# Half-row input loads and a reordered prologue in the hand-synchronised preact conv kernel

A Trainium2 kernel in raw Bass, reviewed for correctness before it was run.

## The reference

~~~python
import numpy as np
import jax
import jax.numpy as jnp
def _softmax(x, axis=-1):
    return jax.nn.softmax(x, axis=axis)
def _gelu(x):
    return jax.nn.gelu(x, approximate=True)
def _silu(x):
    return jax.nn.silu(x)
def _sigmoid(x):
    return jax.nn.sigmoid(x)
def _layernorm(x, axis=-1, eps=1e-05):
    m = jnp.mean(x, axis=axis, keepdims=True)
    v = jnp.var(x, axis=axis, keepdims=True)
    return (x - m) / jnp.sqrt(v + eps)
def _scatter_add(tgt, idx, src, axis=0):
    return tgt.at[idx].add(src)
def _segment_sum(src, seg, n):
    return jax.ops.segment_sum(src, seg, n)
kernel_name = 'mk_conv_preact_d1_conv_nhwc128_r4_3df941'
def setup_inputs(seed: int=0):
    np.random.seed(seed)
    _w = jnp.asarray
    def _rec_inputs():
        import jax
        import jax.numpy as jnp
        _gk = jax.random.key(seed)
        x = -0.0003957 + 1 * jax.random.normal(jax.random.fold_in(_gk, 1), (32, 56, 56, 32), jnp.float32)
        return x
    x = _rec_inputs()
    def _L0_conv_setup():
        import jax, jax.numpy as jnp
        import numpy as np
        M_FILTERS = 5
        key = jax.random.key(seed)
        ks = jax.random.split(key, 5)
        X = jax.random.normal(ks[0], (32, 56, 56, 32), dtype=jnp.float32)
        W = jax.random.normal(ks[1], (3, 3, 32, 32), dtype=jnp.float32) * 0.1
        beta = jax.random.normal(ks[2], (3,), dtype=jnp.float32)
        v = jax.random.normal(ks[3], (3,), dtype=jnp.float32) * 0.1
        bias = jax.random.normal(ks[4], (3,), dtype=jnp.float32) * 0.1
        return {'X': X, 'W': W, 'beta': beta, 'v': v, 'bias': bias, 'stride': 1}
    _L0_conv_all = _L0_conv_setup()
    _L0_conv_in = {k: v for k, v in _L0_conv_all.items() if k in ('W', 'beta', 'v', 'bias')}
    del _L0_conv_all
    return {'x': x, 'L0_conv_W': _L0_conv_in['W'], 'L0_conv_beta': _L0_conv_in['beta'], 'L0_conv_v': _L0_conv_in['v'], 'L0_conv_bias': _L0_conv_in['bias']}
def reference(x, L0_conv_W, L0_conv_beta, L0_conv_v, L0_conv_bias):
    import jax
    import jax.numpy as jnp
    def _L0_conv_ref(X, W, beta, v, bias, stride):
        import jax, jax.numpy as jnp
        import numpy as np
        M_FILTERS = 5
        M = M_FILTERS
        N = beta.shape[0]
        mean = jnp.mean(W)
        std = jnp.sqrt(jnp.var(W))
        us = jnp.asarray([-1.0 + i * 2.0 / (M - 1) for i in range(M)], dtype=W.dtype)
        B = jnp.sign(W[None] - mean + us[:, None, None, None, None] * std)
        Bf = B.reshape(M, -1).T
        wf = W.reshape(-1)
        alpha = jnp.linalg.solve(Bf.T @ Bf, Bf.T @ wf)
        W_eff = jnp.einsum('m,mhwio->hwio', alpha, B)
        sum_alpha = jnp.sum(alpha)
        def conv(A):
            return jax.lax.conv_general_dilated(A, W_eff, window_strides=(stride, stride), padding='SAME', dimension_numbers=('NHWC', 'HWIO', 'NHWC'))
        out = jnp.zeros(conv(jnp.zeros_like(X)).shape, dtype=X.dtype)
        for n in range(N):
            An = jnp.sign(jnp.clip(X + v[n], 0.0, 1.0) - 0.5)
            out = out + beta[n] * (conv(An) + sum_alpha * bias[n])
        return out
    def _gn(v, G=32, eps=1e-05):
        B_, H_, W_, C_ = v.shape
        g = v.reshape(B_, H_, W_, G, C_ // G)
        m = jnp.mean(g, axis=(1, 2, 4), keepdims=True)
        s = jnp.var(g, axis=(1, 2, 4), keepdims=True)
        return ((g - m) / jnp.sqrt(s + eps)).reshape(v.shape)
    def _ln_c(v, eps=1e-06):
        m = jnp.mean(v, axis=-1, keepdims=True)
        s = jnp.var(v, axis=-1, keepdims=True)
        return (v - m) / jnp.sqrt(s + eps)
    def _ln_t(v, eps=1e-05):
        m = jnp.mean(v, axis=-1, keepdims=True)
        s = jnp.var(v, axis=-1, keepdims=True)
        return (v - m) / jnp.sqrt(s + eps)
    def _to_tokens(v):
        B_, H_, W_, C_ = v.shape
        return v.reshape(B_, H_ * W_, C_)
    def _from_tokens(t, like):
        return t.reshape(like.shape)
    x = x + _L0_conv_ref(_gn(x), L0_conv_W, L0_conv_beta, L0_conv_v, L0_conv_bias, 1)
    return x
_drawn_inputs = setup_inputs
def setup_inputs(seed=0):
    import zlib
    import numpy as np
    out = dict(_drawn_inputs(seed))
    spreads = {}
    factors = {'L0_conv_bias': 34.0}
    for name, (base, spread) in spreads.items():
        noise = np.random.default_rng([zlib.crc32(name.encode()), seed]).standard_normal(out[name].shape)
        drawn = base * np.exp(spread * noise) if base else spread * noise
        out[name] = jnp.asarray(drawn.astype(out[name].dtype))
    for name, factor in factors.items():
        out[name] = (out[name] * factor).astype(out[name].dtype)
    return out
~~~

## The kernel before

This version passed the check below.

~~~python
from contextlib import ExitStack
import concourse.bass as bass
from concourse import mybir
FP32 = mybir.dt.float32
FP16 = mybir.dt.float16
ALU = mybir.AluOpType
ACT = mybir.ActivationFunctionType
AX = mybir.AxisListType
IMAGES, H, W, C = 32, 56, 56, 32
TAPS = 3
N_ACT = 3
M_FIL = 5
PAIRS = IMAGES // 2
ROWS = 2 * H
G = 4
BLOCKS = W // G
POS = BLOCKS * ROWS
HP = H + 2
BLK = 2 * HP
CHUNKS = 4
CB = [4, 4, 4, 2]
CO = [4, 4, 4, 3]
BANK = 512
UNROLL = 4
AHEAD = 3
GRID = 2.0 ** 9
LO_SCALE = 2.0 ** 10
W_SCALE = 2.0 ** 10
ROUND = 1.5 * 2.0 ** 23
GN_EPS = 1e-5
GC = C // 2
GP = GC * (M_FIL + 1)
def preact_conv_kernel(nc, x, w, beta, v, bias, out):
    ctx = ExitStack()
    with ctx:
        def sb(name, shape, dt=FP32):
            return ctx.enter_context(nc.sbuf_tensor(name, shape, dt))
        def ps(name, shape):
            return ctx.enter_context(nc.psum_tensor(name, shape, FP32))
        def sem(name):
            return ctx.enter_context(nc.semaphore(name))
        x_nat = [sb(f"x_nat{i}", [ROWS, W * C]) for i in range(UNROLL)]
        y_nat = [sb(f"y_nat{i}", [ROWS, W * C]) for i in range(2)]
        x_ch = [sb(f"x_ch{i}", [128, 2, BLOCKS, H]) for i in range(2)]
        signs = [sb(f"signs{i}", [128, N_ACT, BLOCKS, 2, H], FP16) for i in range(2)]
        part1 = sb("part1", [128, POS], FP16)
        part2 = sb("part2", [128, POS], FP16)
        part3 = sb("part3", [128, POS], FP16)
        part4 = sb("part4", [128, POS], FP16)
        half_hi = sb("half_hi", [128, POS], FP16)
        s_even = [sb(f"s_even{i}", [128, 2, BLOCKS * BLK], FP16) for i in range(2)]
        s_odd = [sb(f"s_odd{i}", [128, 2, (BLOCKS + 1) * BLK], FP16) for i in range(2)]
        y_ch = [sb(f"y_ch{i}", [128, 4 * ROWS]) for i in range(2)]
        raw_stats = [sb(f"raw_stats{i}", [128, 2, 2, 6]) for i in range(2)]
        lane_stats = [sb(f"lane_stats{i}", [128, 2, 3]) for i in range(2)]
        spread_stats = [sb(f"spread_stats{i}", [128, G, 6]) for i in range(2)]
        moments = [sb(f"moments{i}", [128, 2, 2]) for i in range(2)]
        var_eps = sb("var_eps", [128, 2])
        root = sb("root", [128, 2])
        inv_root = sb("inv_root", [128, 2])
        twice_dev = sb("twice_dev", [128, 2])
        neg_thr = [sb(f"neg_thr{i}", [128, N_ACT, 2]) for i in range(2)]
        ident = sb("ident", [128, 128])
        own_group = sb("own_group", [128, G])
        same_ch = sb("same_ch", [128, G, C])
        same_ch_row = sb("same_ch_row", [128, C])
        wait_carrier = sb("wait_carrier", [128, 2, 2])
        opening = sb("opening", [128, 8])
        ones = sb("ones", [128, 128])
        eps_col = sb("eps_col", [128, 1])
        params = sb("params", [128, 3, N_ACT])
        magn = sb("magn", [128, N_ACT])
        pick = sb("pick", [128, 2, N_ACT])
        order = sb("order", [128, 2, N_ACT])
        tmp = sb("tmp", [128, 9, N_ACT])
        ratio_hi = sb("ratio_hi", [128, 2])
        ratio_lo = sb("ratio_lo", [128, 2])
        w_raw = sb("w_raw", [128, TAPS, 2, C])
        filt = sb("filt", [128, TAPS, 2, C, M_FIL + 1])
        gram_prod = sb("gram_prod", [GP, M_FIL + 1, GC])
        w_stat = sb("w_stat", [128, 16])
        w_bias = sb("w_bias", [128, M_FIL])
        gram_lane = sb("gram_lane", [GP, M_FIL + 1])
        gram_spread = sb("gram_spread", [GP, M_FIL, M_FIL + 1])
        own_filter = sb("own_filter", [GP, M_FIL])
        same_col = sb("same_col", [GP, GC])
        gram = sb("gram", [128, M_FIL, M_FIL + 1])
        outer = sb("outer", [128, M_FIL, M_FIL + 1])
        neg_row = sb("neg_row", [128, M_FIL, M_FIL + 1])
        alpha = sb("alpha", [128, M_FIL])
        inv = sb("inv", [128, M_FIL])
        size = sb("size", [128, 3])
        w_eff = sb("w_eff", [128, TAPS, 2, C])
        w_mm = sb("w_mm", [128, 3, TAPS, 2, C], FP16)
        y_scale = sb("y_scale", [128, 1])
        y_const = sb("y_const", [128, 1])
        x_ps = [ps(f"x_ps{i}", [128, BANK]) for i in range(2)]
        conv_ps = [ps(f"conv_ps{i}", [128, BANK]) for i in range(2)]
        y_ps = [ps(f"y_ps{i}", [128, BANK]) for i in range(2)]
        stat_ps = ps("stat_ps", [128, BANK])
        w_ps = ps("w_ps", [128, BANK])
        x_loaded = [sem(f"x_loaded{i}") for i in range(UNROLL)]
        x_transposed = sem("x_transposed")
        x_copied = [sem(f"x_copied{i}") for i in range(2)]
        lanes_ready = sem("lanes_ready")
        gathered = sem("gathered")
        moments_ready = sem("moments_ready")
        root_ready = sem("root_ready")
        thr_ready = sem("thr_ready")
        signed = sem("signed")
        hi_made, lo_made = sem("hi_made"), sem("lo_made")
        shifted_hi = [sem(f"shifted_hi{i}") for i in range(2)]
        shifted_lo = [sem(f"shifted_lo{i}") for i in range(2)]
        conv_done = sem("conv_done")
        y_scaled = [sem(f"y_scaled{i}") for i in range(2)]
        y_transposed = sem("y_transposed")
        y_added = [sem(f"y_added{i}") for i in range(2)]
        y_stored = [sem(f"y_stored{i}") for i in range(2)]
        ident_zero, ident_ready = sem("ident_zero"), sem("ident_ready")
        same_ch_ready = sem("same_ch_ready")
        pads_ready = sem("pads_ready")
        ratios_ready = sem("ratios_ready")
        params_loaded = sem("params_loaded")
        bias_loaded = sem("bias_loaded")
        w_loaded = sem("w_loaded")
        consts_ready = sem("consts_ready")
        w_lane_stats = sem("w_lane_stats")
        w_summed = sem("w_summed")
        w_var_ready = sem("w_var_ready")
        w_root_ready = sem("w_root_ready")
        w_bias_ready = sem("w_bias_ready")
        w_signed = sem("w_signed")
        w_copied = sem("w_copied")
        corners_zero = sem("corners_zero")
        gram_made = sem("gram_made")
        gram_lanes = sem("gram_lanes")
        gram_summed = sem("gram_summed")
        w_ready = sem("w_ready")
        out_terms_ready = sem("out_terms_ready")
        vec = sem("vec")
        lo_parts = sem("lo_parts")
        x_pairs = x.rearrange("(n a) h w c -> n (a h) (w c)", a=2)
        out_pairs = out.rearrange("(n a) h w c -> n (a h) (w c)", a=2)
        OPEN = 1
        def place(j, k, depth):
            return k % depth, (UNROLL // depth) * j + k // depth
        def stages(k0):
            return dict(load=k0 + UNROLL < PAIRS and k0 >= 0, bring=k0 + AHEAD < PAIRS,
                        stats=0 <= k0 + 2 < PAIRS, weigh=0 <= k0 + 1 < PAIRS, conv=k0 >= 0)
        HALF = C * 31
        LOOP = 3
        FULL = dict(load=True, bring=True, stats=True, weigh=True, conv=True)
        def main_steps(eng, step):
            with eng.Fori(0, LOOP) as j:
                for k in range(UNROLL):
                    step(j, k, **FULL)
            for k in range(UNROLL):
                step(LOOP, k, **stages(UNROLL * LOOP + k))
        def load_filter(eng, o):
            eng.dma_start(w_raw[C * o:C * (o + TAPS), :, o, :], w.rearrange("a k i o -> (k i) a o"))\
                .then_inc(w_loaded, 16)
        block = ctx.enter_context(nc.Block())
        @block.sync
        def _(sp):
            load_filter(sp, 0)
            for k in range(UNROLL):
                sp.dma_start(x_nat[k][:], x_pairs[k]).then_inc(x_loaded[k], 16)
            sp.dma_start(params[:, 2, :], bias.partition_broadcast(128)).then_inc(bias_loaded, 16)
            def step(j, k, load, bring, stats, weigh, conv):
                if weigh:
                    b, uses = place(j, k + 1, 2)
                    for part, made, shifted in ((0, hi_made, shifted_hi), (1, lo_made, shifted_lo)):
                        sp.wait_ge(made, 4 * j + k + 2)
                        sp.dma_start(s_odd[b][0:64, part, BLK:], s_even[b][64:128, part, :])\
                            .then_inc(shifted[b], 16)
                        sp.dma_start(s_odd[b][64:128, part, 0:BLOCKS * BLK], s_even[b][0:64, part, :])\
                            .then_inc(shifted[b], 16)
                if conv:
                    b, uses = place(j, k, 2)
                    sp.wait_ge(y_added[1], OPEN + 2 * (4 * j + k) + 1)
                    sp.dma_start(out_pairs[4 * j + k][:, 0:HALF], y_nat[b][:, 0:HALF]).then_inc(y_stored[b], 16)
                    sp.wait_ge(y_added[1], OPEN + 2 * (4 * j + k + 1))
                    if load:
                        s, _ = place(j, k, UNROLL)
                        sp.dma_start(x_nat[s][:], x_pairs[4 * j + k + UNROLL]).then_inc(x_loaded[s], 16)
                    sp.dma_start(out_pairs[4 * j + k][:, HALF:], y_nat[b][:, HALF:]).then_inc(y_stored[b], 16)
            step(0, -1, **stages(-1))
            main_steps(sp, step)
            for b in range(2):
                sp.wait_ge(y_stored[b], 16 * (OPEN + PAIRS))
        @block.gpsimd
        def _(pool):
            for i, p in enumerate((beta, v)):
                pool.dma_start(params[:, i, :], p.partition_broadcast(128)).then_inc(params_loaded, 16)
            pool.memset(ident[:], 0.0).then_inc(ident_zero, 1)
            pool.wait_ge(ident_zero, 1)
            pool.affine_select(out=ident[:], in_=ident[:], compare_op=ALU.not_equal, fill=1.0, base=0,
                               pattern=[[-1, 128]], channel_multiplier=1).then_inc(ident_ready, 1)
            for i, (s, n) in enumerate([(conv_done, 1), (y_transposed, 1), (y_scaled[0], 1), (y_scaled[1], 1),
                                        (y_added[0], 1), (y_added[1], 1), (y_stored[0], 16), (y_stored[1], 16)]):
                pool.memset(opening[:, i:i + 1], 0.0).then_inc(s, n)
            for b in range(2):
                edge = s_even[b][:].rearrange("p s (r h) -> p (s r) h", h=HP)
                pool.memset(edge[:, :, 0], 0.0).then_inc(pads_ready, 1)
                pool.memset(edge[:, :, HP - 1], 0.0).then_inc(pads_ready, 1)
                pool.memset(s_odd[b][:, :, 0:BLK], 0.0).then_inc(pads_ready, 1)
                pool.memset(s_odd[b][:, :, BLOCKS * BLK:], 0.0).then_inc(pads_ready, 1)
            pool.wait_ge(w_loaded, 32)
            pool.tensor_copy(filt[0:96, :, 0, :, M_FIL], w_raw[0:96, :, 0, :]).then_inc(w_copied, 1)
            pool.wait_ge(w_copied, 1)
            pool.wait_ge(w_signed, M_FIL)
            pool.memset(filt[0:C, :, 1, :, 0:M_FIL], 0.0).then_inc(corners_zero, 1)
            pool.memset(filt[3 * C:4 * C, :, 0, :, 0:M_FIL], 0.0).then_inc(corners_zero, 1)
            pool.wait_ge(corners_zero, 2)
            pool.wait_ge(ratios_ready, 1)
            def step(j, k, load, bring, stats, weigh, conv):
                if not weigh:
                    return
                r = 4 * j + k + 1
                b, _ = place(j, k + 1, 2)
                if conv:
                    pool.wait_ge(lo_made, r)
                    pool.wait_ge(conv_done, OPEN + CHUNKS * (r - 1))
                else:
                    pool.wait_ge(pads_ready, 8)
                for n, part in ((1, part3), (2, part4)):
                    pool.wait_ge(signed, 6 * r + 2 * n)
                    pool.tensor_tensor(wait_carrier[:, n - 1, :], ratio_lo[:], ratio_lo[:], ALU.add)
                    pool.tensor_scalar(part[:], signs[b][:, n].rearrange("p i a h -> p (i a h)"),
                                       ratio_lo[:, n - 1:n], 1.0, ALU.mult, ALU.mult).then_inc(lo_parts, 1)
                pool.wait_ge(lo_parts, 2 * (r + 1))
                pool.tensor_tensor(s_even[b][:, 1, :].rearrange("p (r h) -> p r h", h=HP)[:, :, 1:1 + H],
                                   part3[:].rearrange("p (r h) -> p r h", h=H),
                                   part4[:].rearrange("p (r h) -> p r h", h=H), ALU.add).then_inc(lo_made, 1)
            step(0, -1, **stages(-1))
            main_steps(pool, step)
        @block.scalar
        def _(act):
            load_filter(act, 1)
            def copy_in(j, k, c):
                q = k + AHEAD
                b, _ = place(j, q, 2)
                if c == 0 and not (isinstance(j, int) and 4 * j + q < 2):
                    act.wait_ge(signed, 6 * (4 * j + q - 1))
                act.wait_ge(x_transposed, CHUNKS * (4 * j + q) + c + 1)
                n = CB[c]
                act.activation(x_ch[b][:, :, 4 * c:4 * c + n, :].rearrange("p a i h -> p i a h"),
                               x_ps[c % 2][:, 0:n * ROWS].rearrange("p (i a h) -> p i a h", a=2, h=H),
                               ACT.Copy).then_inc(x_copied[c % 2], 1)
            def sign(j, k, n, a):
                b, _ = place(j, k, 2)
                act.activation(signs[b][:, n, :, a, :], x_ch[b][:, a], ACT.Sign,
                               bias=neg_thr[b][:, n, a:a + 1]).then_inc(signed, 1)
            def take_root(j, k):
                b, _ = place(j, k + 2, 2)
                act.wait_ge(moments_ready, 2 * (4 * j + k + 3))
                act.activation(root[:], moments[b][:, :, 1], ACT.Sqrt, bias=eps_col[:]).then_inc(root_ready, 1)
            def scale_out(j, k, c):
                b = c % 2
                act.wait_ge(conv_done, OPEN + CHUNKS * (4 * j + k) + c + 1)
                act.wait_ge(y_transposed, OPEN + CHUNKS * (4 * j + k) + c - 1 if c else
                            OPEN + CHUNKS * (4 * j + k))
                n = CB[c] * ROWS
                if CO[c] > CB[c]:
                    act.activation(y_ch[b][0:C, n:n + ROWS], conv_ps[b][0:C, n:n + ROWS], ACT.Copy,
                                   scale=y_scale[0:C, :])
                act.activation(y_ch[b][:, 0:n], conv_ps[b][:, 0:n], ACT.Copy,
                               scale=y_scale[:]).then_inc(y_scaled[b], 1)
            def step(j, k, load, bring, stats, weigh, conv):
                if weigh:
                    sign(j, k + 1, 2, 1)
                    sign(j, k + 1, 0, 0)
                if conv:
                    scale_out(j, k, 0)
                if weigh:
                    sign(j, k + 1, 0, 1)
                if conv:
                    scale_out(j, k, 1)
                if stats:
                    take_root(j, k)
                if bring:
                    copy_in(j, k, 0)
                if stats:
                    act.wait_ge(thr_ready, 3 * (4 * j + k + 3))
                    if not (isinstance(j, int) and 4 * j + k < 0):
                        act.wait_ge(hi_made, 4 * j + k + 1)
                        act.wait_ge(lo_made, 4 * j + k + 1)
                    sign(j, k + 2, 1, 0)
                if conv:
                    scale_out(j, k, 2)
                if bring:
                    copy_in(j, k, 1)
                if stats:
                    sign(j, k + 2, 1, 1)
                if conv:
                    scale_out(j, k, 3)
                if bring:
                    copy_in(j, k, 2)
                    copy_in(j, k, 3)
                if stats:
                    sign(j, k + 2, 2, 0)
            act.wait_ge(w_var_ready, 1)
            act.activation(w_stat[:, 5:6], w_stat[:, 4:5], ACT.Sqrt).then_inc(w_root_ready, 1)
            for c in range(CHUNKS):
                copy_in(0, -3, c)
            act.wait_ge(w_bias_ready, M_FIL)
            for m in range(M_FIL):
                act.activation(filt[:, :, :, :, m], w_raw[:], ACT.Sign, bias=w_bias[:, m:m + 1]).then_inc(w_signed, 1)
            copy_in(0, -2, 0)
            copy_in(0, -2, 1)
            act.wait_ge(consts_ready, 1)
            take_root(0, -2)
            copy_in(0, -2, 2)
            copy_in(0, -2, 3)
            act.wait_ge(thr_ready, 3)
            for n, a in ((1, 0), (1, 1), (2, 0), (2, 1), (0, 0), (0, 1)):
                sign(0, 0, n, a)
            take_root(0, -1)
            for c in range(CHUNKS):
                copy_in(0, -1, c)
            act.wait_ge(thr_ready, 6)
            for n, a in ((1, 0), (1, 1), (2, 0)):
                sign(0, 1, n, a)
            act.wait_ge(out_terms_ready, 1)
            main_steps(act, step)
        @block.vector
        def _(dve):
            done = {"n": 0, "base": 0}
            def mark(ins):
                ins.then_inc(vec, 1)
                done["n"] += 1
            def count():
                return done["n"]
            def settle(n=None):
                dve.wait_ge(vec, done["base"] + (done["n"] if n is None else n))
            def link(ins):
                mark(ins)
                settle()
            tt, ts, stt = nc.vector.tensor_tensor, nc.vector.tensor_scalar, nc.vector.scalar_tensor_tensor
            nc.vector.memset(w_raw[0:C, :, 1, :], 0.0)
            nc.vector.memset(w_raw[3 * C:4 * C, :, 0, :], 0.0)
            for i in range(2):
                mark(nc.vector.memset(lane_stats[i][:], 1.0))
            nc.vector.memset(ones[:], 1.0)
            nc.vector.memset(eps_col[:], GN_EPS).then_inc(consts_ready, 1)
            def masks():
                dve.wait_ge(ident_ready, 1)
                mark(nc.vector.reduce_sum(own_group[:], ident[:].rearrange("p (g c) -> p g c", g=G), axis=AX.X))
                mark(nc.vector.reduce_sum(same_ch_row[:], ident[:].rearrange("p (g c) -> p c g", g=G), axis=AX.X))
                n = count()
                col = ident[0:GP, 0:GP].rearrange("p (c m) -> p m c", c=GC)
                mark(nc.vector.reduce_sum(own_filter[:], col[:, 0:M_FIL], axis=AX.X))
                mark(nc.vector.reduce_sum(same_col[:], col.rearrange("p m c -> p c m"), axis=AX.X))
                settle(n)
                nc.vector.tensor_copy(same_ch[:], same_ch_row[:].unsqueeze(1).broadcast_to([128, G, C]))\
                    .then_inc(same_ch_ready, 1)
            def filter_lanes():
                dve.wait_ge(w_loaded, 32)
                link(nc.vector.bn_stats(w_stat[0:96, 6:12], w_raw[0:96, :, 0, :]))
                link(nc.vector.bn_aggr(w_stat[0:96, 0:2], w_stat[0:96, 6:12]))
                link(tt(w_stat[0:96, 2:3], w_stat[0:96, 0:1], w_stat[0:96, 0:1], ALU.mult))
                tt(w_stat[0:96, 1:2], w_stat[0:96, 1:2], w_stat[0:96, 2:3], ALU.add).then_inc(w_lane_stats, 1)
            def filter_var():
                dve.wait_ge(w_summed, 1)
                link(ts(w_stat[:, 12:14], w_ps[:, 0:2], 1.0 / 96, None, ALU.mult))
                link(tt(w_stat[:, 3:4], w_stat[:, 12:13], w_stat[:, 12:13], ALU.mult))
                tt(w_stat[:, 4:5], w_stat[:, 13:14], w_stat[:, 3:4], ALU.subtract).then_inc(w_var_ready, 1)
            def filter_bias():
                dve.wait_ge(w_root_ready, 1)
                dve.wait_ge(w_var_ready, 1)
                link(nc.vector.reciprocal(w_stat[:, 14:15], w_stat[:, 5:6]))
                link(tt(w_stat[:, 14:15], w_stat[:, 14:15], w_stat[:, 4:5], ALU.mult))
                link(tt(w_stat[:, 15:16], w_stat[:, 14:15], w_stat[:, 5:6], ALU.add))
                for m in range(M_FIL):
                    u = -1.0 + m * 2.0 / (M_FIL - 1)
                    stt(w_bias[:, m:m + 1], w_stat[:, 15:16], 0.5 * u, w_stat[:, 12:13],
                        ALU.mult, ALU.subtract).then_inc(w_bias_ready, 1)
            def order_beta():
                link(stt(magn[:], params[:, 0, :], -1.0, params[:, 0, :], ALU.mult, ALU.max))
                mark(nc.vector.tensor_copy(tmp[:, 1, :], params[:, 0, :]))
                mark(ts(tmp[:, 2, :], params[:, 1, :], 0.5, 0.5, ALU.subtract, ALU.mult))
                mark(tt(tmp[:, 0, 1:2], magn[:, 1:2], magn[:, 2:3], ALU.is_ge))
                link(tt(tmp[:, 0, 0:1], magn[:, 1:2], magn[:, 2:3], ALU.max))
                link(tt(pick[:, 0, 0:1], magn[:, 0:1], tmp[:, 0, 0:1], ALU.is_ge))
                link(ts(pick[:, 1, 0:1], pick[:, 0, 0:1], -1.0, 1.0, ALU.mult, ALU.add))
                link(tt(pick[:, 0, 1:2], tmp[:, 0, 1:2], pick[:, 1, 0:1], ALU.mult))
                link(tt(pick[:, 0, 2:3], pick[:, 1, 0:1], pick[:, 0, 1:2], ALU.subtract))
                link(ts(pick[:, 1, 1:3], pick[:, 0, 1:3], -1.0, 1.0, ALU.mult, ALU.add))
                src = tmp[:, 1:3, :]
                mark(tt(tmp[:, 3:5, :], src, pick[:, 0:1, :].broadcast_to([128, 2, N_ACT]), ALU.mult))
                mark(tt(tmp[:, 5:7, 0:2], src[:, :, 1:3], pick[:, 1:2, 1:3].broadcast_to([128, 2, 2]), ALU.mult))
                link(tt(tmp[:, 7:9, 0:2], src[:, :, 0:1].broadcast_to([128, 2, 2]),
                        pick[:, 0:1, 1:3].broadcast_to([128, 2, 2]), ALU.mult))
                mark(nc.vector.reduce_sum(order[:, :, 0], tmp[:, 3:5, :], axis=AX.X))
                link(tt(order[:, :, 1:3], tmp[:, 5:7, 0:2], tmp[:, 7:9, 0:2], ALU.add))
            def split_ratios():
                link(ts(tmp[:, 5, 0:1], order[:, 0, 0:1], 0.0, None, ALU.is_equal))
                link(tt(tmp[:, 5, 1:2], tmp[:, 5, 0:1], order[:, 0, 0:1], ALU.add))
                link(nc.vector.reciprocal(tmp[:, 5, 2:3], tmp[:, 5, 1:2]))
                link(ts(tmp[:, 6, 0:2], order[:, 0, 1:3], tmp[:, 5, 2:3], None, ALU.mult))
                link(ts(tmp[:, 7, 0:2], tmp[:, 6, 0:2], GRID, ROUND, ALU.mult, ALU.add))
                link(ts(ratio_hi[:], tmp[:, 7, 0:2], ROUND, 1.0 / GRID, ALU.subtract, ALU.mult))
                link(tt(tmp[:, 3, 0:2], tmp[:, 6, 0:2], ratio_hi[:], ALU.subtract))
                ts(ratio_lo[:], tmp[:, 3, 0:2], LO_SCALE, None, ALU.mult).then_inc(ratios_ready, 1)
            def filter_gram():
                dve.wait_ge(gram_made, 1)
                link(tt(gram_prod[:], w_ps[0:GP, 0:GP].rearrange("p (c m) -> p m c", c=GC),
                        same_col[:].unsqueeze(1).broadcast_to([GP, M_FIL + 1, GC]), ALU.mult))
                link(nc.vector.reduce_sum(gram_lane[:], gram_prod[:], axis=AX.X))
                tt(gram_spread[:], own_filter[:].unsqueeze(2).broadcast_to([GP, M_FIL, M_FIL + 1]),
                   gram_lane[:].unsqueeze(1).broadcast_to([GP, M_FIL, M_FIL + 1]), ALU.mult).then_inc(gram_lanes, 1)
            def eliminate(m):
                g = gram[:]
                r = M_FIL - 1 - m
                mark(nc.vector.reciprocal(inv[:, m:m + 1], g[:, m, m:m + 1]))
                if r:
                    link(tt(outer[:, m + 1:, m + 1:], g[:, m, m + 1:M_FIL].unsqueeze(2).broadcast_to([128, r, r + 1]),
                            g[:, m, m + 1:].unsqueeze(1).broadcast_to([128, r, r + 1]), ALU.mult))
                    mark(stt(gram[:, m + 1:, m + 1:], outer[:, m + 1:, m + 1:], inv[:, m:m + 1],
                             g[:, m + 1:, m + 1:], ALU.mult, ALU.subtract))
                    n = count()
                    mark(ts(neg_row[:, m, m + 1:], g[:, m, m + 1:], inv[:, m:m + 1], -1.0, ALU.mult, ALU.mult))
                else:
                    n = count()
                    settle()
                mark(ts(alpha[:, m:m + 1], g[:, m, M_FIL:], inv[:, m:m + 1], None, ALU.mult))
                settle(n)
            def substitute():
                settle()
                for m in range(M_FIL - 1, 0, -1):
                    link(stt(alpha[:, 0:m], neg_row[:, 0:m, m], alpha[:, m:m + 1], alpha[:, 0:m], ALU.mult, ALU.add))
            def filter_parts():
                flat_w = w_eff[:].rearrange("p a o c -> p (a o c)")
                fl = [filt[:, :, :, :, m].rearrange("p a o c -> p (a o c)") for m in range(M_FIL)]
                dve.wait_ge(corners_zero, 2)
                mark(stt(w_stat[:, 6:11], alpha[:], -1.0, alpha[:], ALU.mult, ALU.max))
                link(ts(flat_w, fl[0], alpha[:, 0:1], None, ALU.mult))
                mark(nc.vector.reduce_sum(size[:, 0:1], w_stat[:, 6:11], axis=AX.X))
                link(stt(flat_w, fl[1], alpha[:, 1:2], flat_w, ALU.mult, ALU.add))
                mark(nc.vector.reciprocal(size[:, 1:2], size[:, 0:1]))
                link(stt(flat_w, fl[2], alpha[:, 2:3], flat_w, ALU.mult, ALU.add))
                mark(ts(size[:, 2:3], size[:, 1:2], W_SCALE, None, ALU.mult))
                link(stt(flat_w, fl[3], alpha[:, 3:4], flat_w, ALU.mult, ALU.add))
                mark(ts(y_scale[:], size[:, 0:1], order[:, 0, 0:1], 1.0 / W_SCALE, ALU.mult, ALU.mult))
                link(stt(flat_w, fl[4], alpha[:, 4:5], flat_w, ALU.mult, ALU.add))
                wm = [w_mm[:, i].rearrange("p a o c -> p (a o c)") for i in range(3)]
                link(ts(wm[0], flat_w, size[:, 2:3], None, ALU.mult))
                stt(wm[1], flat_w, size[:, 2:3], wm[0], ALU.mult, ALU.subtract).then_inc(w_ready, 1)
                ts(wm[2], wm[0], 1.0 / LO_SCALE, None, ALU.mult).then_inc(w_ready, 1)
            def out_const():
                mark(nc.vector.reduce_sum(w_stat[:, 0:1], alpha[:], axis=AX.X))
                dve.wait_ge(bias_loaded, 16)
                link(tt(tmp[:, 0, :], params[:, 0, :], params[:, 2, :], ALU.mult))
                link(nc.vector.reduce_sum(w_stat[:, 1:2], tmp[:, 0, :], axis=AX.X))
                tt(y_const[:], w_stat[:, 0:1], w_stat[:, 1:2], ALU.mult).then_inc(out_terms_ready, 1)
                dve.wait_ge(out_terms_ready, 1)
            def flat(b, n):
                return signs[b][:, n].rearrange("p i a h -> p (i a h)")
            def rows(t):
                return t.rearrange("p (r h) -> p r h", h=H)
            def add_x(j, k, c):
                b, _ = place(j, k, 2)
                s, _ = place(j, k, UNROLL)
                dve.wait_ge(y_transposed, OPEN + CHUNKS * (4 * j + k) + c + 1)
                lo, hi = max(16 * c - 1, 0), min(16 * c + 15, W)
                off = C if c == 0 else 0
                stt(y_nat[b][:, C * lo:C * hi], y_ps[c % 2][0:ROWS, off:off + C * (hi - lo)],
                    y_const[0:ROWS, :], x_nat[s][:, C * lo:C * hi],
                    ALU.add, ALU.add).then_inc(y_added[c % 2], 1)
            def lane_moments(j, k, half):
                b, _ = place(j, k, 2)
                for i in range(2):
                    dve.wait_ge(x_copied[i], 2 * (4 * j + k) + half + 1)
                for a in range(2):
                    mark(nc.vector.bn_stats(raw_stats[b][:, a, half, :],
                                            x_ch[b][:, a, 7 * half:7 * half + 7, :].rearrange("p i h -> p (i h)")))
            def spread_lanes(j, k):
                b, _ = place(j, k, 2)
                for a in range(2):
                    mark(nc.vector.bn_aggr(lane_stats[b][:, a, 1:3],
                                           raw_stats[b][:, a].rearrange("p i s -> p (i s)")))
                settle()
                tt(spread_stats[b][:], own_group[:].unsqueeze(2).broadcast_to([128, G, 6]),
                   lane_stats[b][:].rearrange("p a s -> p (a s)").unsqueeze(1).broadcast_to([128, G, 6]),
                   ALU.mult).then_inc(lanes_ready, 1)
            def pair_moments(j, k):
                q = 4 * j + k
                b, _ = place(j, k, 2)
                st = stat_ps[:, 0:G * 6].rearrange("p (g a s) -> p g a s", g=G, a=2)
                for a in range(2):
                    nc.vector.bn_aggr(moments[b][:, a, :], st[:, :, a, :]).then_inc(moments_ready, 1)
                dve.wait_ge(moments_ready, 2 * (q + 1))
                mark(ts(var_eps[:], moments[b][:, :, 1], GN_EPS, None, ALU.add))
            def thresholds(j, k):
                q = 4 * j + k
                b, _ = place(j, k, 2)
                dve.wait_ge(root_ready, q + 1)
                link(nc.vector.reciprocal(inv_root[:], root[:]))
                link(tt(twice_dev[:], var_eps[:], inv_root[:], ALU.mult))
                link(tt(twice_dev[:], twice_dev[:], root[:], ALU.add))
                for n in range(N_ACT):
                    stt(neg_thr[b][:, n, :], twice_dev[:], order[:, 1, n:n + 1], moments[b][:, :, 0],
                        ALU.mult, ALU.subtract).then_inc(thr_ready, 1)
            def weigh_sign(j, k, n, part):
                b, _ = place(j, k, 2)
                dve.wait_ge(signed, 6 * (4 * j + k) + 2 * n)
                mark(ts(part[:], flat(b, n), ratio_hi[:, n - 1:n], None, ALU.mult))
            def sum_high(j, k, before=True):
                r = 4 * j + k
                b, _ = place(j, k, 2)
                dve.wait_ge(signed, 6 * (r + 1))
                if before:
                    dve.wait_ge(conv_done, OPEN + CHUNKS * (r - 1))
                else:
                    dve.wait_ge(pads_ready, 8)
                tt(s_even[b][:, 0, :].rearrange("p (r h) -> p r h", h=HP)[:, :, 1:1 + H], rows(half_hi[:]),
                   signs[b][:, 0].rearrange("p i a h -> p (i a) h"), ALU.add).then_inc(hi_made, 1)
            def step(j, k, load, bring, stats, weigh, conv):
                if stats:
                    lane_moments(j, k + 2, 1)
                    settle()
                if weigh:
                    weigh_sign(j, k + 1, 1, part1)
                if stats:
                    spread_lanes(j, k + 2)
                if weigh:
                    dve.wait_ge(signed, 6 * (4 * j + k + 1) + 4)
                if stats:
                    dve.wait_ge(gathered, 4 * j + k + 3)
                if weigh:
                    weigh_sign(j, k + 1, 2, part2)
                if stats:
                    pair_moments(j, k + 2)
                if weigh:
                    settle()
                    link(tt(half_hi[:], part1[:], part2[:], ALU.add))
                    sum_high(j, k + 1)
                if stats:
                    thresholds(j, k + 2)
                dve.wait_ge(y_stored[k % 2], 16 * (OPEN + 4 * j + 2 * (k // 2)))
                add_x(j, k, 0)
                add_x(j, k, 1)
                if bring:
                    lane_moments(j, k + AHEAD, 0)
                add_x(j, k, 2)
                add_x(j, k, 3)
            filter_lanes()
            masks()
            filter_var()
            filter_bias()
            dve.wait_ge(params_loaded, 32)
            order_beta()
            lane_moments(0, 0, 0)
            lane_moments(0, 0, 1)
            settle()
            spread_lanes(0, 0)
            split_ratios()
            dve.wait_ge(gathered, 1)
            pair_moments(0, 0)
            thresholds(0, 0)
            filter_gram()
            lane_moments(0, 1, 0)
            dve.wait_ge(gram_summed, 1)
            link(nc.vector.tensor_copy(gram[:], w_ps[:, 128:128 + 30].rearrange("p (m n) -> p m n", m=M_FIL)))
            eliminate(0)
            eliminate(1)
            lane_moments(0, 1, 1)
            eliminate(2)
            weigh_sign(0, 0, 1, part1)
            spread_lanes(0, 1)
            eliminate(3)
            eliminate(4)
            substitute()
            weigh_sign(0, 0, 2, part2)
            dve.wait_ge(gathered, 2)
            pair_moments(0, 1)
            link(tt(half_hi[:], part1[:], part2[:], ALU.add))
            sum_high(0, 0, before=False)
            thresholds(0, 1)
            filter_parts()
            out_const()
            lane_moments(0, 2, 0)
            start = done["n"]
            with dve.Fori(0, LOOP) as j:
                done["base"] = UNROLL * MARKS_PER_STEP * j
                for k in range(UNROLL):
                    step(j, k, **FULL)
                assert done["n"] - start == UNROLL * MARKS_PER_STEP, (done["n"] - start) / UNROLL
            done["base"], done["n"] = 0, start + UNROLL * MARKS_PER_STEP * LOOP
            for k in range(UNROLL):
                step(LOOP, k, **stages(UNROLL * LOOP + k))
        @block.tensor
        def _(pe):
            def bring_in(j, k, c):
                q = k + AHEAD
                s, uses = place(j, q, UNROLL)
                if c == 0:
                    pe.wait_ge(x_loaded[s], 16 * (uses + 1))
                if not (isinstance(j, int) and 4 * j + q == 0 and c < 2):
                    pe.wait_ge(x_copied[c % 2], 2 * (4 * j + q) + c // 2)
                for i in range(CB[c]):
                    blk = 4 * c + i
                    last = nc.tensor.transpose(x_ps[c % 2][:, i * ROWS:(i + 1) * ROWS],
                                               x_nat[s][:, 128 * blk:128 * (blk + 1)], ident[0:ROWS, 0:ROWS])
                last.then_inc(x_transposed, 1)
            def gather_lanes(j, k):
                q = 4 * j + k + 2
                b, _ = place(j, k + 2, 2)
                pe.wait_ge(lanes_ready, q + 1)
                if not (isinstance(j, int) and q == 0):
                    pe.wait_ge(moments_ready, 2 * q)
                nc.tensor.matmul(stat_ps[:, 0:6 * G], same_ch[:].rearrange("p g c -> p (g c)"),
                                 spread_stats[b][:].rearrange("p g s -> p (g s)"),
                                 start=True, stop=True).then_inc(gathered, 1)
            PRODUCTS = [(0, 0), (0, 1), (1, 2)]
            def convolve(j, k, c, stats=False):
                b, uses = place(j, k, 2)
                bank = c % 2
                pe.wait_ge(y_scaled[bank], OPEN + 2 * (4 * j + k) + c // 2)
                even = s_even[b][:].rearrange("p s (r h) -> p s r h", h=HP)
                odd = s_odd[b][:].rearrange("p s (r h) -> p s r h", h=HP)
                for n, (part, kind) in enumerate(PRODUCTS):
                    if n == 1 and stats:
                        gather_lanes(j, k)
                    if c == 0 and n in (0, 2):
                        made, shifted = ((hi_made, shifted_hi), (lo_made, shifted_lo))[part]
                        pe.wait_ge(made, 4 * j + k + 1)
                        pe.wait_ge(shifted[b], 32 * (uses + 1))
                    for t in range(TAPS):
                        first, end = n == 0 and t == 0, n == 2 and t == TAPS - 1
                        wt = w_mm[:, kind, t].rearrange("p o c -> p (o c)")
                        r0 = 2 * 4 * c
                        nc.tensor.matmul(conv_ps[bank][0:64, 0:CO[c] * ROWS], wt,
                                         odd[:, part, r0:r0 + 2 * CO[c], t:t + H], start=first, stop=end)
                        last = nc.tensor.matmul(conv_ps[bank][64:128, 0:CB[c] * ROWS], wt,
                                                even[:, part, r0:r0 + 2 * CB[c], t:t + H], start=first, stop=end)
                last.then_inc(conv_done, 1)
            def bring_out(j, k, c):
                bank = c % 2
                pe.wait_ge(y_scaled[bank], OPEN + 2 * (4 * j + k) + c // 2 + 1)
                pe.wait_ge(y_added[bank], OPEN + 2 * (4 * j + k) + c // 2)
                for i in range(CO[c]):
                    p = 128 if i < CB[c] else C
                    last = nc.tensor.transpose(y_ps[bank][0:ROWS, 128 * i:128 * i + p],
                                               y_ch[bank][0:p, i * ROWS:(i + 1) * ROWS], ident[0:p, 0:p])
                last.then_inc(y_transposed, 1)
            def step(j, k, load, bring, stats, weigh, conv):
                if conv:
                    convolve(j, k, 0)
                    convolve(j, k, 1, stats)
                if bring:
                    bring_in(j, k, 0)
                if conv:
                    bring_out(j, k, 0)
                    convolve(j, k, 2)
                if bring:
                    bring_in(j, k, 1)
                if conv:
                    bring_out(j, k, 1)
                    convolve(j, k, 3)
                if bring:
                    bring_in(j, k, 2)
                if conv:
                    bring_out(j, k, 2)
                if bring:
                    bring_in(j, k, 3)
                if conv:
                    bring_out(j, k, 3)
            pe.wait_ge(w_lane_stats, 1)
            pe.wait_ge(consts_ready, 1)
            nc.tensor.matmul(w_ps[:, 0:2], ones[0:96, :], w_stat[0:96, 0:2], start=True, stop=True)\
                .then_inc(w_summed, 1)
            pe.wait_ge(ident_ready, 1)
            for c in range(CHUNKS):
                bring_in(0, -3, c)
            bring_in(0, -2, 0)
            bring_in(0, -2, 1)
            pe.wait_ge(same_ch_ready, 1)
            gather_lanes(0, -2)
            pe.wait_ge(w_signed, M_FIL)
            pe.wait_ge(w_copied, 1)
            for a in range(TAPS):
                for h in range(C // GC):
                    col = slice(GC * h, GC * (h + 1))
                    fc = filt[0:96, a, 0, col, :].rearrange("p c m -> p (c m)")
                    last = nc.tensor.matmul(w_ps[0:GP, 0:GP], fc, fc, start=a + h == 0,
                                            stop=(a + 1) * (h + 1) == TAPS * (C // GC))
            last.then_inc(gram_made, 1)
            bring_in(0, -2, 2)
            bring_in(0, -2, 3)
            pe.wait_ge(gram_lanes, 1)
            nc.tensor.matmul(w_ps[:, 128:128 + 30], ones[0:GP, :], gram_spread[:].rearrange("p m n -> p (m n)"),
                             start=True, stop=True).then_inc(gram_summed, 1)
            bring_in(0, -1, 0)
            bring_in(0, -1, 1)
            gather_lanes(0, -1)
            bring_in(0, -1, 2)
            bring_in(0, -1, 3)
            pe.wait_ge(w_ready, 2)
            main_steps(pe, step)
MARKS_PER_STEP = 13
_INS = ["x", "L0_conv_W", "L0_conv_beta", "L0_conv_v", "L0_conv_bias"]
def kernel(**inputs):
    import numpy as np
    import concourse.bacc as bacc
    from concourse.bass_utils import run_bass_kernel_spmd
    nc = bacc.Bacc("TRN2", target_bir_lowering=False, num_devices=1)
    arrays, args = {}, []
    for name in _INS:
        a = np.ascontiguousarray(inputs[name])
        arrays[f"in_{name}"] = a
        args.append(nc.dram_tensor(f"in_{name}", a.shape, mybir.dt.from_np(a.dtype), kind="ExternalInput").ap())
    out = nc.dram_tensor("out_0", inputs["x"].shape, FP32, kind="ExternalOutput").ap()
    preact_conv_kernel(nc, *args, out)
    r = run_bass_kernel_spmd(nc, [arrays], core_ids=[0])
    return r.results[0]["out_0"]
~~~

## The change

The change shortens start-up and refills the input buffers earlier. Each image pair is loaded as two column halves, so that the first transposes can begin once the first half is in SBUF and a slot can be refilled half by half as its rows are consumed. The small parameter loads move from the GpSimd queue to the SP and ACT queues. The ACT, DVE and PE prologues are reordered so that the first pair's signs, high part and filter weights are finished before the second pair's statistics.

~~~diff
--- before.py
+++ after.py
@@ -147,8 +147,9 @@
         def stages(k0):
             return dict(load=k0 + UNROLL < PAIRS and k0 >= 0, bring=k0 + AHEAD < PAIRS,
                         stats=0 <= k0 + 2 < PAIRS, weigh=0 <= k0 + 1 < PAIRS, conv=k0 >= 0)
         HALF = C * 31
+        HALVES = [slice(0, HALF), slice(HALF, W * C)]
         LOOP = 3
         FULL = dict(load=True, bring=True, stats=True, weigh=True, conv=True)
         def main_steps(eng, step):
             with eng.Fori(0, LOOP) as j:
@@ -161,11 +162,19 @@
                 .then_inc(w_loaded, 16)
         block = ctx.enter_context(nc.Block())
         @block.sync
         def _(sp):
+            def load_x(j, k, half):
+                s, _ = place(j, k, UNROLL)
+                sp.dma_start(x_nat[s][:, HALVES[half]], x_pairs[4 * j + k][:, HALVES[half]])\
+                    .then_inc(x_loaded[s], 16)
             load_filter(sp, 0)
-            for k in range(UNROLL):
-                sp.dma_start(x_nat[k][:], x_pairs[k]).then_inc(x_loaded[k], 16)
+            load_x(0, 0, 0)
+            load_x(0, 0, 1)
+            sp.dma_start(params[:, 1, :], v.partition_broadcast(128)).then_inc(params_loaded, 16)
+            for k in range(1, UNROLL):
+                load_x(0, k, 0)
+                load_x(0, k, 1)
             sp.dma_start(params[:, 2, :], bias.partition_broadcast(128)).then_inc(bias_loaded, 16)
             def step(j, k, load, bring, stats, weigh, conv):
                 if weigh:
                     b, uses = place(j, k + 1, 2)
@@ -176,23 +185,19 @@
                         sp.dma_start(s_odd[b][64:128, part, 0:BLOCKS * BLK], s_even[b][0:64, part, :])\
                             .then_inc(shifted[b], 16)
                 if conv:
                     b, uses = place(j, k, 2)
-                    sp.wait_ge(y_added[1], OPEN + 2 * (4 * j + k) + 1)
-                    sp.dma_start(out_pairs[4 * j + k][:, 0:HALF], y_nat[b][:, 0:HALF]).then_inc(y_stored[b], 16)
-                    sp.wait_ge(y_added[1], OPEN + 2 * (4 * j + k + 1))
-                    if load:
-                        s, _ = place(j, k, UNROLL)
-                        sp.dma_start(x_nat[s][:], x_pairs[4 * j + k + UNROLL]).then_inc(x_loaded[s], 16)
-                    sp.dma_start(out_pairs[4 * j + k][:, HALF:], y_nat[b][:, HALF:]).then_inc(y_stored[b], 16)
+                    for half, cols in enumerate(HALVES):
+                        sp.wait_ge(y_added[1], OPEN + 2 * (4 * j + k) + half + 1)
+                        if load:
+                            load_x(j, k + UNROLL, half)
+                        sp.dma_start(out_pairs[4 * j + k][:, cols], y_nat[b][:, cols]).then_inc(y_stored[b], 16)
             step(0, -1, **stages(-1))
             main_steps(sp, step)
             for b in range(2):
                 sp.wait_ge(y_stored[b], 16 * (OPEN + PAIRS))
         @block.gpsimd
         def _(pool):
-            for i, p in enumerate((beta, v)):
-                pool.dma_start(params[:, i, :], p.partition_broadcast(128)).then_inc(params_loaded, 16)
             pool.memset(ident[:], 0.0).then_inc(ident_zero, 1)
             pool.wait_ge(ident_zero, 1)
             pool.affine_select(out=ident[:], in_=ident[:], compare_op=ALU.not_equal, fill=1.0, base=0,
                                pattern=[[-1, 128]], channel_multiplier=1).then_inc(ident_ready, 1)
@@ -236,8 +241,9 @@
             main_steps(pool, step)
         @block.scalar
         def _(act):
             load_filter(act, 1)
+            act.dma_start(params[:, 0, :], beta.partition_broadcast(128)).then_inc(params_loaded, 16)
             def copy_in(j, k, c):
                 q = k + AHEAD
                 b, _ = place(j, q, 2)
                 if c == 0 and not (isinstance(j, int) and 4 * j + q < 2):
@@ -309,16 +315,18 @@
             copy_in(0, -2, 0)
             copy_in(0, -2, 1)
             act.wait_ge(consts_ready, 1)
             take_root(0, -2)
+            act.wait_ge(thr_ready, 3)
+            sign(0, 0, 1, 0)
             copy_in(0, -2, 2)
+            sign(0, 0, 1, 1)
             copy_in(0, -2, 3)
-            act.wait_ge(thr_ready, 3)
-            for n, a in ((1, 0), (1, 1), (2, 0), (2, 1), (0, 0), (0, 1)):
+            for n, a in ((2, 0), (2, 1), (0, 0), (0, 1)):
                 sign(0, 0, n, a)
-            take_root(0, -1)
             for c in range(CHUNKS):
                 copy_in(0, -1, c)
+            take_root(0, -1)
             act.wait_ge(thr_ready, 6)
             for n, a in ((1, 0), (1, 1), (2, 0)):
                 sign(0, 1, n, a)
             act.wait_ge(out_terms_ready, 1)
@@ -563,23 +571,24 @@
             dve.wait_ge(gram_summed, 1)
             link(nc.vector.tensor_copy(gram[:], w_ps[:, 128:128 + 30].rearrange("p (m n) -> p m n", m=M_FIL)))
             eliminate(0)
             eliminate(1)
-            lane_moments(0, 1, 1)
+            weigh_sign(0, 0, 1, part1)
             eliminate(2)
-            weigh_sign(0, 0, 1, part1)
-            spread_lanes(0, 1)
             eliminate(3)
             eliminate(4)
             substitute()
             weigh_sign(0, 0, 2, part2)
+            link(tt(half_hi[:], part1[:], part2[:], ALU.add))
+            sum_high(0, 0, before=False)
+            filter_parts()
+            lane_moments(0, 1, 1)
+            settle()
+            spread_lanes(0, 1)
+            out_const()
             dve.wait_ge(gathered, 2)
             pair_moments(0, 1)
-            link(tt(half_hi[:], part1[:], part2[:], ALU.add))
-            sum_high(0, 0, before=False)
             thresholds(0, 1)
-            filter_parts()
-            out_const()
             lane_moments(0, 2, 0)
             start = done["n"]
             with dve.Fori(0, LOOP) as j:
                 done["base"] = UNROLL * MARKS_PER_STEP * j
@@ -593,10 +602,10 @@
         def _(pe):
             def bring_in(j, k, c):
                 q = k + AHEAD
                 s, uses = place(j, q, UNROLL)
-                if c == 0:
-                    pe.wait_ge(x_loaded[s], 16 * (uses + 1))
+                if c < 2:
+                    pe.wait_ge(x_loaded[s], 16 * (2 * uses + c + 1))
                 if not (isinstance(j, int) and 4 * j + q == 0 and c < 2):
                     pe.wait_ge(x_copied[c % 2], 2 * (4 * j + q) + c // 2)
                 for i in range(CB[c]):
                     blk = 4 * c + i
@@ -692,11 +701,11 @@
             nc.tensor.matmul(w_ps[:, 128:128 + 30], ones[0:GP, :], gram_spread[:].rearrange("p m n -> p (m n)"),
                              start=True, stop=True).then_inc(gram_summed, 1)
             bring_in(0, -1, 0)
             bring_in(0, -1, 1)
-            gather_lanes(0, -1)
             bring_in(0, -1, 2)
             bring_in(0, -1, 3)
+            gather_lanes(0, -1)
             pe.wait_ge(w_ready, 2)
             main_steps(pe, step)
 MARKS_PER_STEP = 13
 _INS = ["x", "L0_conv_W", "L0_conv_beta", "L0_conv_v", "L0_conv_bias"]
~~~

## The check

The check is the build for the chip, then a run in the instruction-level simulator with its race detector on. The run must end, and the outputs must be finite and agree with the reference within bounds. The ways it can end:

A. it passes
B. a data race: two accesses to the same memory (SBUF, PSUM or DRAM) that nothing orders, a PSUM bank conflict among them
C. a semaphore race: a wait that different increments can meet, or an increment or clear that is not ordered with a wait and can change what the wait sees
D. deadlock or hang: instructions wait on each other for ever, whether the build finds the cycle, the simulator stops, or the run times out
E. NaN or inf turns up in an output or on the way
F. wrong values: finite, but they differ from the reference by more than the check allows
G. a read of memory that was never written or still holds another tile's data, or an access out of bounds
H. the build refuses the kernel: no space, an operand or instruction that the hardware rules do not allow, or a check of the builder such as low-precision accumulation
I. the chip stops the program with an error

## The review, before the run

**x_loaded (least trust).** `load_x` issues two DMAs per pair, and both do `.then_inc(x_loaded[s], 16)`. PE now waits `16 * (2 * uses + c + 1)` for `c < 2`.
- The geometry is right. `HALF` is 992; chunk 0 reads columns 0..511 and chunk 1 reads 512..1023, so chunk 1 needs both halves.
- The ordering is not. `load_x(0, 0, 0)` and `load_x(0, 0, 1)` are issued back to back, and PE's first wait is `x_loaded[0] >= 16` while 32 increments are in flight.
- The Trainium skill's DMA page says a DMA's 16 counts come from engines that finish independently, and that two DMAs in flight on one semaphore can meet a wait with a mixture of counts. Here 112 rows spread over 16 engines, so eight engines done with both halves and eight with neither already give 16. Sharing the SP queue does not order the completions.
- In the steady state nothing waits for half 0 to land before half 1 is issued either.
- In the old kernel, DMA waits asked for everything issued so far on that semaphore. `shifted_hi`/`shifted_lo` and `y_stored` are split per buffer for that purpose. The new chunk 0 wait is the first partial one.

**part2 (second real suspicion).** The DVE prologue now reads `weigh_sign(0, 0, 2, part2)` and then `link(tt(half_hi[:], part1[:], part2[:], ALU.add))`.
- `weigh_sign` only marks, and `link` settles after its instruction. No wait separates the write of part2 from its read.
- Before the change, `pair_moments(0, 1)` stood between them, and its `dve.wait_ge(moments_ready, ...)` covered part2 by in-order completion. `step` has an explicit `settle()` at this place.
- The skill's VectorE page says that the pipeline drain does not make a same-engine read-after-write safe. The rest of this DVE code puts a wait at every such read. This is a data race, but it comes later than PE's first load wait.
- part1 is safe, because `eliminate(2)` settles after it.

**Refill of x_nat.** Half 0 is overwritten after `y_added[1] >= OPEN + 2r + 1`, which is chunk 1's add. Chunks 0 and 1 read columns 0..991, exactly half 0. Half 1 waits for chunk 3. The transposes of pair r precede its convolution. Safe.

**Counts.** Each pair adds 32 to `x_loaded`, and `uses` is `j + q // 4`, so the totals agree on every trip. `load` is false for the last four pairs. `y_stored` still gets 32 per pair, and its waits are unchanged.

**Parameters.** v comes from SP and beta from ACT, 16 each. DVE waits for the full 32. Safe.

**Deadlock in the prologue.**
- `bring_in(0, -1, 2)` needs `x_copied[0] >= 5`, which `copy_in(0, -1, 0)` supplies. That copy needs `signed >= 6`, and all six signs of pair 0 precede it on ACT.
- PE's moved `gather_lanes(0, -1)` needs `lanes_ready >= 2`. DVE reaches that after `filter_parts`, which needs pool's corners and comes after the waits for pair 0's signs.
- ACT's `take_root(0, -1)` now follows all four copies, of which the moved gather requires the first two. No cycle is found.

**Other reorderings.**
- `lane_moments(0, 1, 1)` is followed by `settle()` before `spread_lanes(0, 1)`.
- `out_const` still waits on `out_terms_ready`.
- `thresholds(0, 1)` settles var_eps through its first `link`.
- The loop body's marks are unchanged, so `MARKS_PER_STEP = 13` holds.

**PSUM, shapes, numerics.** No bank gains a new reader or writer, the arithmetic is the same, and the half slices cover 0..1791 without overlap.

Both suspicions remain open. The load wait is reached first in the run. If the detector takes DMAs of one queue as ordered, the part2 race is what remains.

Chances: A 5%, B 41%, C 48%, D 2%, E 1%, F 1%, G 1%, H 1%, I 0%.

Forecast: C

## The result

The version failed with a semaphore race.

~~~text
SemaphoreRace: PE (I-1568) waits for semaphore $100 x_loaded0 >= 16, which can be met by SP (I-53) (incremented it to 16) and also by SP (I-54) (incremented it to 32): on hardware the wait may pass after either.
~~~

## The repair

A later version passed the same check. Against the failing version:

~~~diff
--- before.py
+++ after.py
@@ -99,7 +99,7 @@
         y_ps = [ps(f"y_ps{i}", [128, BANK]) for i in range(2)]
         stat_ps = ps("stat_ps", [128, BANK])
         w_ps = ps("w_ps", [128, BANK])
-        x_loaded = [sem(f"x_loaded{i}") for i in range(UNROLL)]
+        x_loaded = [[sem(f"x_{half}_loaded{i}") for i in range(UNROLL)] for half in ("left", "right")]
         x_transposed = sem("x_transposed")
         x_copied = [sem(f"x_copied{i}") for i in range(2)]
         lanes_ready = sem("lanes_ready")
@@ -166,7 +166,7 @@
             def load_x(j, k, half):
                 s, _ = place(j, k, UNROLL)
                 sp.dma_start(x_nat[s][:, HALVES[half]], x_pairs[4 * j + k][:, HALVES[half]])\
-                    .then_inc(x_loaded[s], 16)
+                    .then_inc(x_loaded[half][s], 16)
             load_filter(sp, 0)
             load_x(0, 0, 0)
             load_x(0, 0, 1)
@@ -578,6 +578,7 @@
             eliminate(4)
             substitute()
             weigh_sign(0, 0, 2, part2)
+            settle()
             link(tt(half_hi[:], part1[:], part2[:], ALU.add))
             sum_high(0, 0, before=False)
             filter_parts()
@@ -604,7 +605,7 @@
                 q = k + AHEAD
                 s, uses = place(j, q, UNROLL)
                 if c < 2:
-                    pe.wait_ge(x_loaded[s], 16 * (2 * uses + c + 1))
+                    pe.wait_ge(x_loaded[c][s], 16 * (uses + 1))
                 if not (isinstance(j, int) and 4 * j + q == 0 and c < 2):
                     pe.wait_ge(x_copied[c % 2], 2 * (4 * j + q) + c // 2)
                 for i in range(CB[c]):
~~~

## Which parts matter

Each of these was run through the same check:

- only the part of the repair at lines 581 to 581 (from `link(tt(half_hi[:], part1[:], part2[:], ALU.add))`) of the failing version: failed with a semaphore race, as before
- the repair without its part at lines 581 to 581 (from `link(tt(half_hi[:], part1[:], part2[:], ALU.add))`) of the failing version: failed with a data race ("RaceCondition: Single-core race (core 0) / READ(part2) without proper synchronization with prior op WRITE(part2) which is DVE instruction #99, but this READ is only synchronized with DVE instructions through #98. / Prior Instruction I-1003 : DVE TensorScalarPtr wait:S[signed]>=4 out=[dt.float16@part2_set:[[1568, 128], [1, 1568]]] in=[dt.float16@signs0_set+3136:[[4704, 128], [1, 1568]], dt.float32@ratio_hi_set+1:[[2, 128], [1, 1]]] op0=AluOpType.mult reverse0=False op1=AluOpType.bypass reverse1=False apply_transpose=False is_tensor_scalar_addr=False is_sc")

## Why

**The fault.** The change splits one load of a pair into two DMAs, and both raise the same semaphore: `.then_inc(x_loaded[s], 16)`. PE then asks for part of the total: `pe.wait_ge(x_loaded[s], 16 * (2 * uses + c + 1))`.

**The arithmetic.** SP issues `load_x(0, 0, 0)` and `load_x(0, 0, 1)` back to back, so `x_loaded[0]` goes to 16 and then 32. PE's first `bring_in(0, -3, 0)` has q = 0, s = 0, uses = 0 and c = 0, so it waits for 16. That wait is meant to say that the left half, columns 0..991, has landed.

Nothing makes SP hold the second DMA until PE has passed that wait, or until the first DMA has landed. Either DMA alone supplies 16. This is the message: `x_loaded0 >= 16` can be met by I-53 "and also by SP (I-54)". From the code, I-53 and I-54 are the left and right loads of pair 0. If the wait passes on a mixture of the two halves' counts, the chunk 0 transposes may read columns 0..511 of `x_nat[0]` before they have arrived.

The wait for c = 1 is sound. It asks for 32 × (uses + 1), which is everything issued on that semaphore so far. The next load into the slot comes only after `y_added[1]` of the pair in it, which follows PE's waits. The old kernel's wait was a full count of the same kind, with one DMA per use.

**The repair.** `x_loaded` becomes two lists, one for each half. The increment goes to `x_loaded[half][s]`, and PE waits on `x_loaded[c][s]` for `16 * (uses + 1)`. Each semaphore then has one DMA per use of the slot. The next one is issued only after the adds that consumed that half of the slot, and these follow PE's wait, so only one increment can meet each wait.

Chunk 1 reads columns 512..1023 and needs both halves. PE has passed the left wait at c = 0 before it waits on the right at c = 1. This cures the ordering and does not merely silence the check.

**The second fault.** The added `settle()` has nothing to do with the semaphore message: that part alone failed "with a semaphore race, as before". It is needed all the same. The repair without it failed with a data race on `part2`.

The prior write in that message waits for `signed` >= 4, reads `signs0` at offset 3136 = 2 × 1568 and uses `ratio_hi` column 1. That is `weigh_sign(0, 0, 2, part2)`. The reader's line is not in the printed text, but the next read in the code is `link(tt(half_hi[:], part1[:], part2[:], ALU.add))`. The write is DVE instruction #99 and the read is synchronised only through #98.

The reorder had removed `dve.wait_ge(gathered, 2)` and `pair_moments(0, 1)`, with its `moments_ready` wait, from between the two. The new `settle()` waits for the mark of the write itself. It adds no mark, so later `vec` counts do not move.

**Not settled.** The runs do not show whether the tool reports the semaphore race first because it comes earlier in the run or because of the order of its checks. The message names only `x_loaded0 >= 16`. The same pattern in the other slots and later trips follows from the code and was not reported separately.

## On a chip

The fault can do harm on a chip: the Trainium skill's DMA page says that two DMAs in flight on one semaphore can fill a wait with a mixture of their per-engine counts, and reports stale partitions seen on trn2 in such a case. Here PE could transpose left-half columns that have not landed and so feed wrong values to the statistics and signs. This rests on that page and on the code; no run on a chip is shown.

## The review in hindsight

The review named the fault and the letter. The deciding step was to evaluate PE's first wait and set it against what SP had already issued: "PE's first wait is `x_loaded[0] >= 16` while 32 increments are in flight". It then refused queue order as an answer: "Sharing the SP queue does not order the completions."

Comparing the new wait with the kernel's other DMA waits, all of which ask for the full count, made the exception stand out.

It also found the second fault, the missing wait between `weigh_sign(0, 0, 2, part2)` and the `link(tt(half_hi[:], ...` line, and noted that `step` has a `settle()` at that place. The run of the repair without that line confirms it.

The ranking between B and C rested on "The load wait is reached first in the run". The outcome agrees, but nothing printed shows that the tool reports in that order, and the close chances reflect this.

## What to carry to other kernels

When one DMA is split into pieces, give each piece that is waited for separately its own semaphore, unless every wait asks for the total of all DMAs that can have been issued on it by the time the wait passes, or the issuing engine waits for each piece to land before it issues the next. In either case, check that the next DMA on a semaphore cannot be issued before the wait for the earlier ones has passed, or at least not before its issuer has waited until the earlier ones have landed. A wait for part of the total is not tied to the piece that was issued first, even on the same queue. When a prologue is reordered, check each same-engine write and read that has moved together: a wait that belonged to the code once between them may have been the only thing ordering them. One reported race does not mean there is only one; here a second appeared once the first was repaired.
